# A change to a kernel

A Trainium2 kernel in raw Bass. Each change is traced through the code before it is run; then its result is given, and at the end why.

## The inputs

From the reference program:

~~~python
kernel_name = 'mk_perceiver_d1_seqx_r2_0f4abe'
~~~

The reference program's inputs, by name, type and shape:

~~~text
x: float32 [16, 64, 512]
ctx_1024: float32 [16, 512, 512]
L0_xattn_Wq: float32 [512, 512]
L0_xattn_bq: float32 [512]
L0_xattn_Wk: float32 [512, 512]
L0_xattn_bk: float32 [512]
L0_xattn_Wv: float32 [512, 512]
L0_xattn_bv: float32 [512]
L0_attn_x_proj_w: float32 [1024, 512]
L0_attn_dt_proj_w: float32 [1024, 512]
L0_attn_dt_proj_b: float32 [1024]
L0_attn_A_log: float32 [1024, 16]
L0_attn_D: float32 [1024]
L0_attn_B_proj_w: float32 [16, 512]
L0_attn_C_proj_w: float32 [16, 512]
L0_attn_conv_w: float32 [1024, 1, 4]
L0_attn_conv_b: float32 [1024]
L0_attn_out_proj_w: float32 [512, 1024]
L0_ffn_gate_weight: float32 [16, 512]
L0_ffn_e_bias: float32 [16]
L0_ffn_gate_proj: float32 [16, 256, 512]
L0_ffn_up_proj: float32 [16, 256, 512]
L0_ffn_down_proj: float32 [16, 512, 256]
~~~

## The kernel

This version passes the check below. Parts that the changes do not touch are left out, as marked.

~~~python
from contextlib import ExitStack
import concourse.bass as bass
from concourse import mybir
ALU = mybir.AluOpType
ACT = mybir.ActivationFunctionType
F32 = mybir.dt.float32
I32 = mybir.dt.int32
U32 = mybir.dt.uint32
AX_X = mybir.AxisListType.X
P = 128
D = 512
DC = D // P
T = 64
NB = 16
S_CTX = 512
KEYS = S_CTX // 2
KC = KEYS // P
G = 4
GB = NB // G
GT = GB * T
NT = GT // P
NU = 2 * GB
TI = T // 2
H = 8
DH = D // H
Q = H * TI
QB = Q // P
DI = 1024
NBK = DI // P
NS = 16
SW = NBK * GT
TAPS = 4
E = 16
TOPK = 4
I = 256
IC = I // P
NG = 4
GBS = (4, 4, 4, 4)
NGR = len(GBS)
GTS = [n * T for n in GBS]
NTS = [n // P for n in GTS]
NUS = [2 * n for n in GBS]
TILE0 = [sum(NTS[:g]) for g in range(NGR)]
UNIT0 = [sum(NUS[:g]) for g in range(NGR)]
NTILES = sum(NTS)
WAVES = ((0, 1, 2), (3,))
WAVE_OF = [w for g in range(NGR) for w in range(len(WAVES)) if g in WAVES[w]]
WTILES = [[TILE0[g] + t for g in gs for t in range(NTS[g])] for gs in WAVES]
CAP = [P * len(t) for t in WTILES]
BLOCKS = [(TOPK * c + E * (P - 1)) // P for c in CAP]
BLOCK0 = [sum(BLOCKS[:w]) for w in range(len(WAVES))]
ROWS = [E * c + b * P - TOPK * c for c, b in zip(CAP, BLOCKS)]
CLEAR_ROWS = 512
CLEARS = [(w, r, min(r + CLEAR_ROWS, ROWS[w])) for w in range(len(WAVES)) for r in range(0, ROWS[w], CLEAR_ROWS)]
CLEAR_UNITS = range(8, 16)
JMAX = max(CAP) // P
NW = 3
NX = 3
REST = 10
OUT_STEP = BLOCKS[0] - REST
EPS = 1e-5
RESET = 1e30
C_BQ = 0
C_BV = C_BQ + DC
C_DTB = C_BV + DC
C_CW = C_DTB + NBK
C_CB = C_CW + NBK * TAPS
C_D = C_CB + NBK
C_A = C_D + NBK
C_BK = C_A + NBK * NS
C_EB = C_BK + DC * H
C_T4 = C_EB + E
C_T16 = C_T4 + NG * NG
C_ID = C_T16 + E * E
C_END = C_ID + P
LEAD, TAIL, PRE = 4, 2, 2
LN_AFTER = 3
SCAN_PARTS = 4
STATS_UNIT = 3
def unit_states(g, k):
    n = NS - LEAD - TAIL - 2
    return list(range(LEAD + k * n // NUS[g + 1], LEAD + (k + 1) * n // NUS[g + 1]))
def scan_parts(q):
    n0 = 2 * SCAN_PARTS
    return [(n // SCAN_PARTS, n % SCAN_PARTS) for n in range(n0, NS * SCAN_PARTS)
            if (n - n0) * (BLOCKS[0] + 1 - REST) // (NS * SCAN_PARTS - n0) - 1 == q]
# ... lines 87 to 103 left out
A_JOBS = a_jobs()
CTX_DONE = [len(A_JOBS) - A_JOBS[::-1].index(("wctx", n)) for n in range(2 * NB)]
CONV_JOBS = [A_JOBS.index(("xp", g)) for g in range(NGR)]
def perceiver_block(nc, x, ctx_t, ctx_n, wq_t, wk_w, wv_t, xp_t, dt_t, bc_t, ow_t, gate_t,
                    eg_t, eu_t, ed_t, params, bc_dram, out):
    with ExitStack() as es:
        def sb(name, cols, dtype=F32, stack=es):
            return stack.enter_context(nc.sbuf_tensor(name, [P, cols], dtype))
        def sem(name):
            return es.enter_context(nc.semaphore(name))
# ... lines 114 to 150 left out
        IO_B, IO_J, IO_C = 0, 1, 1 + JMAX
# ... lines 152 to 162 left out
        with ExitStack() as early:
# ... lines 164 to 171 left out
            XP = 2 * GB * (T + TAPS - 1)
# ... lines 173 to 180 left out
            QT_ = sb("queries_ctx", NU * DC * Q, stack=early)
            QT = [QT_[:, 0:NUS[g] * DC * Q].rearrange("p (u c q) -> p u c q", u=NUS[g], c=DC) for g in range(NGR)]
# ... lines 183 to 201 left out
        def route_buffers(c):
            n = NT * E * E
            if c < NGR - 2:
                return hs_[:, 0:n], hs_[:, n:2 * n], hs_[:, 2 * n:2 * n + 2 * TOPK * NT * E]
            return route_[:, 0:n], route_[:, n:2 * n], pick_[:, :]
        def ffn_xT(c):
            v = pp_ if c < NGR - 2 else route_
            return v[:, 1024:1024 + DC * GTS[c]].rearrange("p (c t) -> p c t", c=DC)
        xd = [nc.dram_tensor(f"dispatched_{w}", (ROWS[w], D), F32, kind="Internal").ap() for w in range(len(WAVES))]
        yd = [nc.dram_tensor(f"expert_out_{w}", (BLOCKS[w] * P, D), F32, kind="Internal").ap() for w in range(len(WAVES))]
        bank = [es.enter_context(nc.psum_tensor(f"bank{i}", [P, 512], F32)) for i in range(8)]
        X = [(bank[0], bank[1]), (bank[2], bank[3])]
# ... lines 214 to 286 left out
        QPAIRS = DC * DC // 2
        class Count:
            n = 0
        def in_phase(c):
            return c < NGR - 2
        block = es.enter_context(nc.Block())
        @block.sync
        def _(sp):
            def load_ctx_t(n):
                if n < 2 * NB:
                    if n >= 2:
                        sp.wait_ge(s_full, n - 1)
                    sp.dma_start(ctxT[n % 2], ctx_t[n // 2, n % 2].rearrange("(c p) k -> p c k", p=P))\
                      .then_inc(ctxT_in[n % 2], 16)
            def load_ctx_n(n):
                if n < 2 * NB:
                    if n >= 2:
                        sp.wait_ge(a_full, CTX_DONE[n - 2])
                    rows = ctx_n[n // 2].rearrange("(j p two) d -> two p j d", p=P, two=2)
                    sp.dma_start(ctxN[n % 2], rows[n % 2]).then_inc(ctxN_in[n % 2], 16)
            def load_proj(g):
                sp.wait_ge(x1_rdy, g + 1)
                sp.dma_start(dtw, dt_t.rearrange("(c p) n -> p c n", p=P)).then_inc(dtw_in, 16)
                sp.dma_start(xp, xp_t.rearrange("(c p) n -> p c n", p=P)).then_inc(xpw_in, 16)
            def bc_of(g):
                n = 2 * NS * P
                v = bc_dram.rearrange("g s t -> (g s t)")[TILE0[g] * n:(TILE0[g] + NTS[g]) * n]
                return v.rearrange("(s t) -> s t", t=GTS[g])
            def store_bc(g):
                sp.wait_ge(bc_rdy, g + 1)
                sp.dma_start(bc_of(g), bcT[g]).then_inc(bc_out, 16)
                sp.wait_ge(bc_out, 16 * (g + 1))
            def load_bc(k):
                if k >= 2:
                    sp.wait_ge(step_done, k - 1)
                g = k // NS
                src = bc_of(g).rearrange("(w s) t -> s w t", w=2)[k % NS]
                sp.dma_start(bcs[k % 2][:, 0:2 * GTS[g]].rearrange("p (w t) -> p w t", w=2),
                             src.unsqueeze(0).to_broadcast([P, 2, GTS[g]])).then_inc(bc_in[k % 2], 16)
            def expert_of(w, j):
                sp.wait_ge(tab_rdy, w + 1)
                return sp.value_load(tabs[w][j:j + 1, 0:1], min_val=0, max_val=E - 1)
            def load_gate_up(w, j):
                q = BLOCK0[w] + j
                e = expert_of(w, j)
                if q >= NW:
                    sp.wait_ge(gu_full, q - NW + 1)
                for p, t in enumerate((eg_t, eu_t)):
                    sp.dma_start(wb_[q % NW][:, p * DC * I:(p + 1) * DC * I],
                                 t[bass.DynSlice(e, 1)].rearrange("o (p c) i -> p (o c i)", p=P)).then_inc(gu_in[q % NW], 16)
            def load_down(w, j):
                q = BLOCK0[w] + j
                e = expert_of(w, j)
                if q >= NW:
                    sp.wait_ge(y_full, q - NW + 1)
                sp.dma_start(wb_[q % NW][:, 2 * DC * I:],
                             ed_t[bass.DynSlice(e, 1)].rearrange("o (p c) d -> p (o c d)", p=P)).then_inc(dn_in[q % NW], 16)
            def load_block_x(w, j):
                q = BLOCK0[w] + j
                sp.wait_ge(tab_rdy, w + 1)
                row = sp.value_load(tabs[w][j:j + 1, 1:2], min_val=0, max_val=ROWS[w] - P)
                if j == 0:
                    sp.wait_ge(dispatched, 16 * TOPK * sum(len(WTILES[v]) for v in range(w + 1)))
                if q >= NX:
                    sp.wait_ge(xt_full, q - NX + 1)
                sp.dma_start(xb[q % NX], xd[w][bass.DynSlice(row, P)]).then_inc(xb_in[q % NX], 16)
            def store_block_y(w, j):
                q = BLOCK0[w] + j
                sp.wait_ge(y_rdy, q + 1)
                sp.dma_start(yd[w][j * P:(j + 1) * P], yb[q % NX]).then_inc(yb_out[q % NX], 16)
            def store_out(n, t):
                sp.wait_ge(comb_done, n + 1)
                sp.dma_start(out[t * P:(t + 1) * P], xs[:, t, :]).then_inc(out_done, 16)
            sp.dma_start(par[:, :], params).then_inc(par_in, 16)
            x_v = x.rearrange("(n p) d -> p n d", p=P)
            sp.dma_start(xs[:, 0:NTS[0], :], x_v[:, 0:NTS[0], :]).then_inc(x_in, 16)
            sp.dma_start(wq, wq_t.rearrange("(c p) e -> p c e", p=P)).then_inc(wq_in, 16)
            sp.dma_start(wkt, wk_w.rearrange("(c p) e -> p c e", p=P)).then_inc(wk_in, 16)
            load_ctx_t(0)
            load_ctx_t(1)
            load_ctx_n(0)
            sp.dma_start(wv, wv_t.rearrange("(c p) e -> p c e", p=P)).then_inc(wv_in, 16)
            sp.dma_start(xs[:, NTS[0]:, :], x_v[:, NTS[0]:, :]).then_inc(xr_in, 16)
            sp.dma_start(bcw, bc_t.rearrange("(c p) e -> p c e", p=P)).then_inc(sw_in, 16)
            sp.dma_start(gwt, gate_t.rearrange("(c p) e -> p c e", p=P)).then_inc(sw_in, 16)
            sp.dma_start(ow, ow_t.rearrange("(k p) d -> p k d", p=P)).then_inc(ow_in, 16)
            for n in range(1, NUS[0] + 1):
                load_ctx_t(n + 1)
                load_ctx_n(n)
            load_proj(0)
            store_bc(0)
            load_bc(0)
            load_bc(1)
            for g in range(NGR - 1):
                for s in range(LEAD):
                    load_bc(g * NS + s + 2)
                for k in range(NUS[g + 1]):
                    n = UNIT0[g + 1] + k + 1
                    load_ctx_t(n + 1)
                    load_ctx_n(n)
                    for s in unit_states(g, k):
                        load_bc(g * NS + s + 2)
                for s in range(NS - TAIL, NS):
                    load_bc(g * NS + s)
                load_proj(g + 1)
                store_bc(g + 1)
                load_bc((g + 1) * NS)
                load_bc((g + 1) * NS + 1)
            sp.wait_ge(ys_rdy, NGR)
            load_bc((NGR - 1) * NS + 2)
            load_bc((NGR - 1) * NS + 3)
            for w in range(len(WAVES)):
                n = BLOCKS[w]
                if w == 0:
                    for j in range(NW):
                        load_gate_up(w, j)
                        load_down(w, j)
                    for j in range(NX):
                        load_block_x(w, j)
                for j in range(-2, n + 1):
                    if 0 <= j + 2 < n - NX:
                        load_block_x(w, j + 2 + NX)
                    if 0 <= j + 1 < n - NW:
                        load_gate_up(w, j + 1 + NW)
                    elif 0 <= j + 1 < n and w == 0:
                        load_gate_up(1, j + 1 + NW - n)
                    if 0 <= j - 1 < n - NW:
                        load_down(w, j - 1 + NW)
                    elif 0 <= j - 1 and w == 0:
                        load_down(1, j - 1 + NW - n)
                    if 0 <= j - 1:
                        store_block_y(w, j - 1)
                    if w == 0 and j == n - 2:
                        for i in range(NX):
                            load_block_x(1, i)
                    if w == 0:
                        for state, part in scan_parts(j - 1):
                            if part == SCAN_PARTS - 1 and state + 2 < NS:
                                load_bc((NGR - 1) * NS + state + 2)
                    elif j % 2 == 0 and (j - 6) // 2 in range(len(WTILES[0])):
                        store_out((j - 6) // 2, WTILES[0][(j - 6) // 2])
            for i, t in enumerate(WTILES[1]):
                store_out(len(WTILES[0]) + i, t)
            sp.wait_ge(out_done, 16 * NTILES)
        @block.tensor
        def _(pe):
            ja, jd, norms = Count(), Count(), Count()
            ha = {}
            def job_a():
                if ja.n >= 2:
                    pe.wait_ge(a_free, ja.n - 1)
                ja.n += 1
                return bank[6 + (ja.n - 1) % 2]
            def job_d():
                if jd.n >= 2:
                    pe.wait_ge(d_free, jd.n - 1)
                jd.n += 1
                return bank[4 + (jd.n - 1) % 2]
            def transposes(src, n):
                per = 512 // (n * P)
                for c0 in range(0, DC, per):
                    b = job_a()
                    for c in range(per):
                        for t in range(n):
                            mm = pe.transpose(b[:, (c * n + t) * P:(c * n + t + 1) * P],
                                              src[:, t, (c0 + c) * P:(c0 + c + 1) * P], ident)
                    mm.then_inc(a_full, 1)
            def norm_transposes(first, n):
                norms.n += 1
                pe.wait_ge(nrm_rdy, norms.n)
                transposes(nrm[:, first:first + n, :], n)
            def ffn_logits(c):
                n = NTS[c]
                fxT = ffn_xT(c)
                pe.wait_ge(fx_rdy, c + 1)
                transposes(fx[:, 0:n, :], n)
                b = job_a()
                pe.wait_ge(fxt_rdy, c + 1)
                for t in range(n):
                    for k in range(DC):
                        mm = pe.matmul(b[:, t * E:(t + 1) * E], fxT[:, k, t * P:(t + 1) * P], gwt[:, k, :],
                                       start=(k == 0), stop=(k == DC - 1))
                mm.then_inc(a_full, 1)
            def positions(c):
                w = WAVE_OF[c]
                at = lambda t: mask_[:, t * E:(t + 1) * E]
                if c == 0:
                    pe.wait_ge(cst_rdy, 1)
                pe.wait_ge(mask_rdy, c + 1)
                b = job_a()
                for t in range(NTS[c]):
                    o = b[:, t * E:(t + 1) * E]
                    before = [v for v in WTILES[w] if v < TILE0[c] + t]
                    for v in before:
                        pe.matmul(o, ones8[:, :].to_broadcast([P, P]), at(v), start=(v == before[0]), stop=False)
                    mm = pe.matmul(o, tri_[:, :], at(TILE0[c] + t), start=not before, stop=True)
                mm.then_inc(a_full, 1)
                if c == WAVES[w][-1]:
                    b = job_a()
                    for v in WTILES[w]:
                        mm = pe.matmul(b[:, 0:E], ones8[:, :].to_broadcast([P, P]), at(v), start=(v == WTILES[w][0]), stop=(v == WTILES[w][-1]))
                    mm.then_inc(a_full, 1)
            def attn_prep(g):
                if g == 0:
                    pe.wait_ge(wq_in, 16)
                pe.wait_ge(a_free, ja.n)
                for m in range(DC):
                    b = job_a()
                    for c in range(DC):
                        mm = pe.matmul(b[:, 0:GTS[g]], wq[:, c, m * P:(m + 1) * P], xT[g][:, c, :],
                                       start=(c == 0), stop=(c == DC - 1))
                    mm.then_inc(a_full, 1)
                pe.wait_ge(a_free, ja.n)
                b = job_d()
                for m in range(DC):
                    mm = pe.matmul(b[0:H, 0:GTS[g]], par[:, C_BK + m * H:C_BK + (m + 1) * H], qT[g][:, m, :],
                                   start=(m == 0), stop=(m == DC - 1))
                mm.then_inc(d_full, 1)
                if g >= 2:
                    ffn_logits(g - 2)
                if g == 0:
                    pe.wait_ge(wk_in, 16)
                gt = GTS[g]
                for c in range(DC):
                    for mp in range(DC // 2):
# ... lines 512 to 556 left out
            def attention(g):
                attn_prep(g)
                scores(g, 0)
                for k in range(NUS[g]):
# ... lines 561 to 565 left out
                    if k == 1 and g >= 2:
                        positions(g - 2)
                    probs_t(n)
                weighted_ctx(UNIT0[g] + NUS[g] - 1)
# ... lines 570 to 586 left out
            def projections(g):
                gt = GTS[g]
                if g == 0:
                    pe.wait_ge(sw_in, 32)
                pe.wait_ge(a_free, ja.n)
                b = job_a()
                for c in range(DC):
                    mm = pe.matmul(b[0:2 * NS, 0:gt], bcw[:, c, :], xT[g][:, c, :], start=(c == 0), stop=(c == DC - 1))
                mm.then_inc(a_full, 1)
                for w, landed in ((dtw, dtw_in), (xp, xpw_in)):
                    pe.wait_ge(landed, 16 * (g + 1))
                    for k in range(0, NBK, 2):
                        b = job_a()
                        for kk in range(2):
                            for c in range(DC):
                                mm = pe.matmul(b[:, kk * gt:(kk + 1) * gt], w[:, c, (k + kk) * P:(k + kk + 1) * P],
                                               xT[g][:, c, :], start=(c == 0), stop=(c == DC - 1))
                        mm.then_inc(a_full, 1)
# ... lines 605 to 650 left out
            def experts(w):
                q0, n = BLOCK0[w], BLOCKS[w]
                pe.wait_ge(d_free, jd.n)
                for j in range(-2, n + 1):
                    if j + 2 < n:
                        block_x_t(q0 + j + 2)
                    if 0 <= j + 1 < n:
                        gate_up(q0 + j + 1)
                    if 0 <= j - 1:
                        down(q0 + j - 1)
                    if 0 <= j < n:
                        hidden_t(q0 + j)
                    if w == 0 and j == OUT_STEP:
                        pe.wait_ge(y_rdy, OUT_STEP)
                        out_proj(NGR - 1)
                    if w == 0 and j == OUT_STEP + 1:
                        ffn_logits(NGR - 1)
                    if w == 0 and j == OUT_STEP + 3:
                        positions(NGR - 1)
            pe.wait_ge(par_in, 16)
            pe.wait_ge(ones_rdy, 1)
# ... lines 672 to 683 left out
            ffn_logits(NGR - 2)
            positions(NGR - 2)
            experts(0)
            experts(1)
        @block.scalar
        def _(act):
            ja, chain, norms = Count(), Count(), Count()
            def step(ins):
                chain.n += 1
                ins.then_inc(act_step, 1)
                act.wait_ge(act_step, chain.n)
            def job_a():
                ja.n += 1
                act.wait_ge(a_full, ja.n)
                return bank[6 + (ja.n - 1) % 2]
            def norm_std(n, var=mv_, std=rstd, first=0):
                norms.n += 1
                act.wait_ge(var_rdy, norms.n)
                v = var[:, :].rearrange("p (n k) -> p n k", k=2)
                act.activation(std[:, first:first + n], v[:, first:first + n, 1], ACT.Sqrt, bias=epsc[:, 0:1])\
                   .then_inc(std_rdy, 1)
# ... lines 705 to 710 left out
            def ffn_logits(c):
                n = NTS[c]
                norm_copy(ffn_xT(c), n)
                act.wait_ge(a_free, ja.n)
                act.nop().then_inc(fxt_rdy, 1)
                b = job_a()
                if c:
                    act.wait_ge(mask_rdy, c)
                act.activation(lgs[:, 0:n * E], b[:, 0:n * E], ACT.Exp, scale=-1.0).then_inc(a_free, 1)
                act.wait_ge(a_free, ja.n)
                act.nop().then_inc(lg_rdy, 1)
            def positions(c):
                n = NTS[c]
                b = job_a()
                if c:
                    act.wait_ge(slot_rdy, c)
                act.activation(pos[:, 0:n * E], b[:, 0:n * E], ACT.Copy).then_inc(a_free, 1)
                act.wait_ge(a_free, ja.n)
                act.nop().then_inc(pos_rdy, 1)
                if c == WAVES[WAVE_OF[c]][-1]:
                    b = job_a()
                    if WAVE_OF[c]:
                        act.wait_ge(tab_rdy, WAVE_OF[c])
                    act.activation(cnt[:, :], b[:, 0:E], ACT.Copy).then_inc(a_free, 1)
                    act.wait_ge(a_free, ja.n)
                    act.nop().then_inc(cnt_rdy, 1)
# ... lines 737 to 775 left out
            def keep_ctx(g, k):
                for half in range(2):
                    b = job_a()
                    act.activation(QT[g][:, k, 2 * half:2 * half + 2, :].rearrange("p c q -> p (c q)"), b[:, :], ACT.Copy)\
                       .then_inc(a_free, 1)
# ... lines 781 to 786 left out
            def attn_end(g):
                for m in range(DC):
                    b = job_a()
                    o = qT[g][:, m, :].rearrange("p (b i two) -> p b i two", two=2, i=TI)
                    act.activation(o, b[:, 0:GTS[g]].rearrange("p (b two i) -> p b i two", two=2, i=TI), ACT.Identity,
                                   bias=par[:, C_BV + m:C_BV + m + 1]).then_inc(a_free, 1)
# ... lines 793 to 823 left out
            def softplus_ln(g):
                act.wait_ge(act_step, chain.n)
                act.activation(sp_tmp[g], sp_tmp[g], ACT.Ln, bias=1.0).then_inc(sp_rdy, 1)
            def silu(g):
                act.wait_ge(conv_done, (g + 1) * NBK // 2)
                act.activation(th_tmp[g], u_s[g], ACT.Tanh, scale=0.5).then_inc(tanh_rdy, 1)
            def y_start(g):
                act.wait_ge(dl_rdy, g + 1)
                if g > 0:
                    act.wait_ge(d_full, sum(1 + n for n in NTS[:g + 1]) + sum(NTS[:g]))
                for k in range(NBK):
                    ins = act.activation(acc[g][:, k, :], th_tmp[g][:, k * GTS[g]:(k + 1) * GTS[g]], ACT.Copy,
                                         scale=par[:, C_D + k:C_D + k + 1])
                ins.then_inc(ys_rdy, 1)
                act.wait_ge(ys_rdy, g + 1)
            def scan_decay(g, j, first=0, end=NBK):
                n = g * NS + j
                gt = GTS[g]
                if j == 0 and first == 0:
                    act.wait_ge(dl_rdy, g + 1)
                if n >= 2 and first == 0:
                    act.wait_ge(scan_rd, n - 1)
                for k in range(first, end):
                    c = C_A + k * NS + j
                    ins = act.activation(dA[n % 2][:, k * gt:(k + 1) * gt], dlt[g][:, k, :], ACT.Exp,
                                         scale=par[:, c:c + 1])
                if end == NBK:
                    ins.then_inc(da_rdy, 1)
            def attention_units(g):
                for k in range(NUS[g]):
                    n = UNIT0[g] + k
                    now = [s + 2 for s in unit_states(g - 1, k)] if g > 0 else []
                    if n == STATS_UNIT:
                        norm_std(NTILES - NTS[0], mv1_, rstd1, NTS[0])
                    exps(n)
                    if now:
                        scan_decay(g - 1, now[0], 0, NBK // 2)
                    normalise(n)
                    if k >= 1:
                        keep_ctx(g, k - 1)
                    if k == 1 and g >= 2:
                        positions(g - 2)
                    if now:
                        scan_decay(g - 1, now[0], NBK // 2)
                    copy_probs(n)
                    for s in now[1:]:
                        scan_decay(g - 1, s)
                keep_ctx(g, NUS[g] - 1)
            def projections(g):
                late = list(range(NS - TAIL + 1, NS)) if g > 0 else []
                norm_std(NTS[g])
                norm_copy(xT[g], NTS[g])
                proj_bc(g)
                for k in range(0, NBK, 2):
                    proj_dt(g, k)
                    if late:
                        scan_decay(g - 1, late.pop(0))
                assert not late
                for k in range(0, NBK, 2):
                    proj_x(g, k)
                    if k == 0:
                        softplus_exp(g)
                    if k == 2 * (LN_AFTER - 1):
                        softplus_ln(g)
                silu(g)
                if g + 1 < NGR:
                    norm_copy(xT[g + 1], NTS[g + 1])
            def block_x_t(q):
                act.wait_ge(xt_full, q + 1)
                act.activation(xbT[q % 2].rearrange("p c t -> p (c t)"), bank[q % 2][:, :], ACT.Copy).then_inc(xt_rdy, 1)
            def gate_tanh(q):
                act.wait_ge(gu_full, q + 1)
                act.activation(hid[q % 2], bank[2 + q % 2][:, 0:I], ACT.Tanh, scale=0.5).then_inc(th_rdy, 1)
            def keep_y(q):
                act.wait_ge(y_full, q + 1)
                if q >= NX:
                    act.wait_ge(yb_out[q % NX], 16 * (q // NX))
                act.activation(yb[q % NX], bank[4 + q % 2][:, :], ACT.Copy).then_inc(y_rdy, 1)
            def hidden_t(q):
                b = job_a()
                act.activation(hidT[q % 2].rearrange("p c t -> p (c t)"), b[:, 0:I], ACT.Copy).then_inc(a_free, 1)
            def experts(w):
                q0, n = BLOCK0[w], BLOCKS[w]
                for j in range(-2, n + 1):
                    if j + 2 < n:
                        block_x_t(q0 + j + 2)
                    if 0 <= j + 1 < n:
                        gate_tanh(q0 + j + 1)
                    if 0 <= j - 1:
                        keep_y(q0 + j - 1)
                    if 0 <= j < n:
                        hidden_t(q0 + j)
                    if w == 0 and j == OUT_STEP:
                        norm_std(NTS[NGR - 1])
                    if w == 0 and j == OUT_STEP + 1:
                        ffn_logits(NGR - 1)
                    if w == 0 and j == OUT_STEP + 3:
                        positions(NGR - 1)
                    if w == 0:
                        for state, part in scan_parts(j):
                            if part == 1 and state + 2 < NS:
                                scan_decay(NGR - 1, state + 2)
            act.wait_ge(par_in, 16)
            act.activation(par[:, C_A:C_A + NBK * NS], par[:, C_A:C_A + NBK * NS], ACT.Exp).then_inc(aexp, 1)
            act.wait_ge(ones_rdy, 1)
            norm_std(NTS[0], mv1_, rstd1)
            norm_copy(xT[0], NTS[0])
            attn_prep(0)
            attention_units(0)
            attn_end(0)
            projections(0)
            for g in range(NGR - 1):
                scan_decay(g, 0)
                scan_decay(g, 1)
                y_start(g)
                if g > 0:
                    norm_std(NTS[g - 1])
                attn_prep(g + 1)
                attention_units(g + 1)
                scan_decay(g, NS - TAIL)
                attn_end(g + 1)
                projections(g + 1)
            scan_decay(NGR - 1, 0)
            scan_decay(NGR - 1, 1)
            y_start(NGR - 1)
            norm_std(NTS[NGR - 2])
            ffn_logits(NGR - 2)
            scan_decay(NGR - 1, 2)
            scan_decay(NGR - 1, 3)
            positions(NGR - 2)
            experts(0)
            experts(1)
        @block.vector
        def _(dve):
            jd, chain, norms, stats = Count(), Count(), Count(), Count()
            def step(ins):
                chain.n += 1
                ins.then_inc(dve_step, 1)
                dve.wait_ge(dve_step, chain.n)
            def job_d():
                jd.n += 1
                dve.wait_ge(d_full, jd.n)
                return bank[4 + (jd.n - 1) % 2]
            def norm_stats(tile0, n, var=mv_, std=rstd, first=0):
                for t in range(n):
                    step(dve.bn_stats(st_[:, 6 * t:6 * t + 6], xs[:, tile0 + t, :]))
                for t in range(n):
                    ins = dve.bn_aggr(var[:, 2 * (first + t):2 * (first + t) + 2], st_[:, 6 * t:6 * t + 6])
                stats.n += 1
                ins.then_inc(var_rdy, 1)
                dve.wait_ge(std_rdy, stats.n)
                step(dve.reciprocal(std[:, first:first + n], std[:, first:first + n]))
            def norm_apply(tile0, n, slot, var=mv_, std=rstd, first=0):
                for t in range(n):
                    q = first + t
                    ins = dve.tensor_scalar(nrm[:, slot + t, :], xs[:, tile0 + t, :], var[:, 2 * q:2 * q + 1],
                                            std[:, q:q + 1], ALU.subtract, ALU.mult)
                norms.n += 1
                ins.then_inc(nrm_rdy, 1)
                dve.wait_ge(nrm_rdy, norms.n)
            def norm(g):
                norm_stats(TILE0[g], NTS[g])
                norm_apply(TILE0[g], NTS[g], 0)
            def ffn_norm(c):
                norm_stats(TILE0[c], NTS[c])
                if c:
                    dve.wait_ge(dispatched, 16 * TOPK * TILE0[c])
                else:
                    dve.wait_ge(cleared, 16 * len(CLEARS))
                for t in range(NTS[c]):
                    ins = dve.tensor_scalar(fx[:, t, :], xs[:, TILE0[c] + t, :], mv_[:, 2 * t:2 * t + 1],
                                            rstd[:, t:t + 1], ALU.subtract, ALU.mult)
                ins.then_inc(fx_rdy, 1)
                dve.wait_ge(fx_rdy, c + 1)
            def key_bias(g):
                b = job_d()
                dve.wait_ge(bc_out, 16 * g) if g else None
                v = b[0:H, 0:GTS[g]].rearrange("p (u i) -> p u i", u=NUS[g]).unsqueeze(2).to_broadcast([H, NUS[g], H, TI])
                m = ident[0:H, 0:H].unsqueeze(1).unsqueeze(3).to_broadcast([H, NUS[g], H, TI])
                dve.tensor_tensor(sb8[g], v, m, ALU.mult).then_inc(d_free, 1)
                dve.wait_ge(d_free, jd.n)
                dve.nop().then_inc(sb8_rdy, 1)
            def neg_max(n):
                dve.wait_ge(s_full, n + 1)
                dve.tensor_reduce(nmax[:, n % 2 * QB:(n % 2 + 1) * QB],
                                  bank[n % 2][:, :].rearrange("p (b k) -> p b k", b=QB), AX_X, ALU.max,
                                  negate=True).then_inc(nm_rdy, 1)
            def add_tiles(g):
                for t in range(NTS[g]):
                    b = job_d()
                    tile = xs[:, TILE0[g] + t, :]
                    dve.tensor_tensor(tile, tile, b[:, :], ALU.add).then_inc(d_free, 1)
                dve.wait_ge(d_free, jd.n)
            def conv_pads(g):
                for s in range(2):
                    ins = dve.memset(xi[g][s][:, :, 0:TAPS - 1], 0.0)
                ins.then_inc(pad_rdy, 1)
            def conv(g, k0):
                n = g * NBK // 2 + k0 // 2
                dve.wait_ge(a_free, CONV_JOBS[g] + k0 // 2 + 1)
                for q in range(TAPS - 1):
                    for kk in range(2):
                        k = k0 + kk
                        v = u[g][:, k, :].rearrange("p (b t) -> p b t", t=T)
                        w = par[:, C_CW + k * TAPS + q:C_CW + k * TAPS + q + 1]
                        src = xi[g][n % 2][:, kk * GBS[g]:(kk + 1) * GBS[g], q:q + T]
                        ins = dve.scalar_tensor_tensor(out=v, in0=src, scalar=w, in1=v, op0=ALU.mult, op1=ALU.add)
                    if q < TAPS - 2:
                        step(ins)
                ins.then_inc(conv_done, 1)
            def scan_inputs(g):
                d = del_s[g]
                dve.wait_ge(sp_rdy, g + 1)
                step(dve.scalar_tensor_tensor(out=d, in0=d, scalar=0.0, in1=sp_tmp[g], op0=ALU.max, op1=ALU.add))
                dve.wait_ge(tanh_rdy, g + 1)
                step(dve.scalar_tensor_tensor(out=th_tmp[g], in0=th_tmp[g], scalar=1.0, in1=u_s[g],
                                              op0=ALU.add, op1=ALU.mult))
                step(dve.scalar_tensor_tensor(out=u_s[g], in0=th_tmp[g], scalar=0.5, in1=d,
                                              op0=ALU.mult, op1=ALU.mult))
                first = d.rearrange("p (m t) -> p m t", t=T)[:, :, 0:1]
                dve.memset(first, RESET).then_inc(dl_rdy, 1)
                dve.wait_ge(dl_rdy, g + 1)
            def invert_sums(n):
                dve.wait_ge(p_exp, n + 1)
                rs = rsum[:, n % 2 * QB:(n % 2 + 1) * QB]
                dve.reciprocal(rs, rs).then_inc(sum_rdy, 1)
            def scan_step(g, j, parts=range(SCAN_PARTS)):
                n = g * NS + j
                gt = GTS[g]
                sw = NBK * gt
                h = hs_[:, 0:sw]
                h3 = h.rearrange("p (k t) -> p k t", k=NBK)
                bs, cs = (bcs[n % 2][:, w * gt:(w + 1) * gt].unsqueeze(1).to_broadcast([P, NBK, gt]) for w in range(2))
                if 0 in parts:
                    dve.wait_ge(bc_in[n % 2], 16 * (n // 2 + 1))
                    step(dve.tensor_tensor(h3, u[g], bs, ALU.mult))
                if 1 in parts:
                    dve.wait_ge(da_rdy, n + 1)
                    dve.tensor_tensor_scan(h, dA[n % 2][:, 0:sw], h, 0.0, ALU.mult, ALU.add).then_inc(scan_rd, 1)
                    dve.wait_ge(scan_rd, n + 1)
                if 2 in parts:
                    step(dve.tensor_tensor(h3, h3, cs, ALU.mult))
                if 3 in parts:
                    if j == 0:
                        dve.wait_ge(ys_rdy, g + 1)
                    dve.tensor_tensor(acc_[:, 0:sw], acc_[:, 0:sw], h, ALU.add).then_inc(step_done, 1)
                    dve.wait_ge(step_done, n + 1)
# ... lines 1071 to 1086 left out
            def route(c):
                nt = NTS[c]
                n = nt * E
                lg, s_, f_ = (v[:, 0:n] for v in (lgs, sc, sfc))
                r_ = rank_[:, TILE0[c] * E:TILE0[c] * E + n]
                tie4, tie16 = par[:, C_T4:C_T4 + NG * NG], par[:, C_T16:C_T16 + E * E]
                eb = par[:, C_EB:C_EB + E].unsqueeze(1).to_broadcast([P, nt, E])
                dve.wait_ge(lg_rdy, c + 1)
                step(dve.tensor_scalar(s_, lg, 1.0, None, ALU.add))
                step(dve.reciprocal(s_, s_))
                tiles = lambda v: v.rearrange("p (t e) -> p t e", t=nt)
                step(dve.tensor_tensor(tiles(f_), tiles(s_), eb, ALU.add))
                f = f_.rearrange("p (r k) -> p r k", k=E // NG)
                m = [gs[:, k * nt * NG:(k + 1) * nt * NG] for k in range(4)]
                x0, x1, x2, x3 = (f[:, :, k] for k in range(4))
                dve.tensor_tensor(m[0], x0, x1, ALU.max)
                dve.tensor_tensor(m[1], x2, x3, ALU.max)
                dve.tensor_tensor(m[2], x0, x1, ALU.add)
                step(dve.tensor_tensor(m[3], x2, x3, ALU.add))
                step(dve.tensor_tensor(m[0], m[0], m[1], ALU.add))
                step(dve.tensor_tensor(m[2], m[2], m[3], ALU.max))
                step(dve.tensor_tensor(m[0], m[0], m[2], ALU.max))
                rank(m[1], tiles(m[0]), NG, tie4, c)
                step(dve.tensor_scalar(m[1], m[1], 2.0, None, ALU.is_lt))
                step(dve.tensor_tensor(f, f, m[1].unsqueeze(2).to_broadcast([P, nt * NG, E // NG]), ALU.mult))
                rank(r_, tiles(f_), E, tie16, c)
                mask = mask_[:, TILE0[c] * E:TILE0[c] * E + n]
                dve.tensor_scalar(mask, r_, float(TOPK), None, ALU.is_lt).then_inc(mask_rdy, 1)
                dve.wait_ge(mask_rdy, c + 1)
                step(dve.tensor_tensor(s_, s_, mask, ALU.mult))
                den = gs[:, 0:nt]
                step(dve.tensor_reduce(den, tiles(s_), AX_X, ALU.add))
                step(dve.tensor_scalar(den, den, 1e-20, None, ALU.add))
                step(dve.reciprocal(den, den))
                step(dve.tensor_scalar(den, den, 0.5, None, ALU.mult))
                step(dve.tensor_tensor(tiles(s_), tiles(s_), den.unsqueeze(2).to_broadcast([P, nt, E]), ALU.mult))
            def slots(c):
                nt, w = NTS[c], WAVE_OF[c]
                n = nt * E
                tiles = lambda v: v[:, 0:n].rearrange("p (t e) -> p t e", t=nt)
                rnk = rank_[:, TILE0[c] * E:TILE0[c] * E + n]
                start = iota[:, IO_C + w * E:IO_C + (w + 1) * E].unsqueeze(1).to_broadcast([P, nt, E])
                pick_c = route_buffers(c)[2]
                pick = [pick_c[:, v * TOPK * n:(v + 1) * TOPK * n].rearrange("p (t k e) -> p t k e", t=nt, k=TOPK) for v in range(2)]
                for k in range(TOPK):
                    dve.scalar_tensor_tensor(out=pick[1][:, :, k, :], in0=rnk.rearrange("p (t e) -> p t e", t=nt), scalar=float(k), in1=tiles(sc),
                                             op0=ALU.is_equal, op1=ALU.mult)
                dve.wait_ge(pos_rdy, c + 1)
                step(dve.tensor_tensor(tiles(pos), tiles(pos), start, ALU.add))
                for k in range(TOPK):
                    ins = dve.scalar_tensor_tensor(out=pick[0][:, :, k, :], in0=rnk.rearrange("p (t e) -> p t e", t=nt), scalar=float(k), in1=tiles(pos),
                                                   op0=ALU.is_equal, op1=ALU.mult)
                step(ins)
                at = slice(TILE0[c] * TOPK, (TILE0[c] + nt) * TOPK)
                step(dve.tensor_reduce(slotf[:, at], pick[0].rearrange("p t k e -> p (t k) e"), AX_X, ALU.add))
                dve.tensor_reduce(wk[:, at], pick[1].rearrange("p t k e -> p (t k) e"), AX_X, ALU.add)
                dve.tensor_copy(slot[:, at], slotf[:, at]).then_inc(slot_rdy, 1)
                dve.wait_ge(slot_rdy, c + 1)
            def block_table(w):
                nblk, base, last, le = (tab_[:, k * E:(k + 1) * E] for k in range(4))
                of, gone, row, entry = (tab_[:, 4 * E + k:4 * E + k + 1] for k in range(4))
                nj = CAP[w] // P
                pick_c = route_buffers(WAVES[w][-1])[2]
                full = pick_c[:, 0:E * nj].rearrange("p (e j) -> p e j", j=nj)
                dve.wait_ge(cnt_rdy, w + 1)
                step(dve.tensor_tensor(full, cnt[:, :].unsqueeze(2).to_broadcast([P, E, nj]),
                                       iota[:, IO_J:IO_J + nj].unsqueeze(1).to_broadcast([P, E, nj]), ALU.is_gt))
                step(dve.tensor_reduce(nblk, full, AX_X, ALU.add))
                lower = pick_c[:, 0:E * E].rearrange("p (i j) -> p i j", i=E)
                step(dve.tensor_tensor(lower, par[:, C_T16:C_T16 + E * E].rearrange("p (i j) -> p i j", i=E),
                                       nblk.unsqueeze(1).to_broadcast([P, E, E]), ALU.mult))
                step(dve.tensor_reduce(base, lower, AX_X, ALU.add))
                step(dve.tensor_tensor(last, base, nblk, ALU.add))
                b = iota[:, IO_B:IO_B + 1]
                step(dve.tensor_scalar(le, last, b, None, ALU.is_le))
                dve.tensor_reduce(of, le, AX_X, ALU.add)
                step(dve.tensor_tensor(le, le, nblk, ALU.mult))
                step(dve.tensor_reduce(gone, le, AX_X, ALU.add))
                step(dve.tensor_tensor(gone, b, gone, ALU.subtract))
                dve.tensor_scalar(row, of, float(CAP[w]), None, ALU.mult)
                step(dve.tensor_scalar(entry, of, float(E - 1), None, ALU.min))
                step(dve.scalar_tensor_tensor(out=row, in0=gone, scalar=float(P), in1=row, op0=ALU.mult, op1=ALU.add))
                dve.tensor_copy(tabs[w][:, 0:1], entry)
                dve.tensor_copy(tabs[w][:, 1:2], row).then_inc(tab_rdy, 1)
                dve.wait_ge(tab_rdy, w + 1)
            def out_slots(w):
                base, moved = tab_[:, E:2 * E], tab_[:, 2 * E:3 * E]
                t0, nt = WTILES[w][0], len(WTILES[w])
                pick = route_buffers(WAVES[w][-1])[2][:, 0:nt * TOPK * E].rearrange("p (t k e) -> p t k e", t=nt, k=TOPK)
                rnk = rank_[:, t0 * E:(t0 + nt) * E].rearrange("p (t e) -> p t e", t=nt)
                at = slice(t0 * TOPK, (t0 + nt) * TOPK)
                step(dve.scalar_tensor_tensor(out=moved, in0=base, scalar=float(P), in1=iota[:, IO_C + w * E:IO_C + (w + 1) * E],
                                              op0=ALU.mult, op1=ALU.subtract))
                for k in range(TOPK):
                    ins = dve.scalar_tensor_tensor(out=pick[:, :, k, :], in0=rnk, scalar=float(k),
                                                   in1=moved.unsqueeze(1).to_broadcast([P, nt, E]), op0=ALU.is_equal, op1=ALU.mult)
                step(ins)
                far = tab_[:, 4 * E + 4:4 * E + 4 + nt * TOPK]
                step(dve.tensor_reduce(far, pick.rearrange("p t k e -> p (t k) e"), AX_X, ALU.add))
                step(dve.tensor_tensor(slotf[:, at], slotf[:, at], far, ALU.add))
                dve.tensor_copy(yslot[:, at], slotf[:, at]).then_inc(yslot_rdy, 1)
                dve.wait_ge(yslot_rdy, w + 1)
            def hidden(q):
                b = bank[2 + q % 2]
                dve.wait_ge(th_rdy, q + 1)
                o = hid[q % 2]
                step(dve.scalar_tensor_tensor(out=o, in0=o, scalar=1.0, in1=b[:, 0:I], op0=ALU.add, op1=ALU.mult))
                dve.tensor_tensor(o, o, b[:, I:2 * I], ALU.mult).then_inc(h_rdy, 1)
            def combine(n, t):
                dve.wait_ge(yg_in[n % 2], 16 * TOPK * (n // 2 + 1))
                tile = xs[:, t, :]
                for k in range(TOPK):
                    c = t * TOPK + k
                    ins = dve.scalar_tensor_tensor(out=tile, in0=yg_[n % 2][:, k, :], scalar=wk[:, c:c + 1], in1=tile,
                                                   op0=ALU.mult, op1=ALU.add)
                    if k < TOPK - 1:
                        step(ins)
                ins.then_inc(comb_done, 1)
            dve.memset(epsc[:, :], EPS)
            dve.memset(hs_[:, 0:P], 1.0)
            dve.memset(ones8[:, :], 1.0).then_inc(ones_rdy, 1)
            dve.memset(fx_[:, :], 0.0).then_inc(zero_rdy, 1)
            conv_pads(0)
            dve.wait_ge(par_in, 16)
            step(dve.tensor_scalar(par[:, C_BQ:C_BQ + DC], par[:, C_BQ:C_BQ + DC], DH ** -0.5, None, ALU.mult))
            step(dve.tensor_scalar(par[:, C_D:C_D + NBK], par[:, C_D:C_D + NBK], 0.5, None, ALU.mult))
            dve.wait_ge(aexp, 1)
            step(dve.tensor_scalar(par[:, C_A:C_A + NBK * NS], par[:, C_A:C_A + NBK * NS], -1.0, None, ALU.mult))
            dve.wait_ge(x_in, 16)
            norm_stats(0, NTS[0], mv1_, rstd1)
            norm_apply(0, NTS[0], 0, mv1_, rstd1)
            key_bias(0)
            for k in range(NUS[0]):
                if k == STATS_UNIT:
                    dve.wait_ge(xr_in, 16)
                    norm_stats(NTS[0], NTILES - NTS[0], mv1_, rstd1, NTS[0])
                neg_max(k)
                invert_sums(k)
            add_tiles(0)
            dve.nop().then_inc(x1_rdy, 1)
            conv_pads(0)
            norm(0)
            norm_apply(TILE0[1], NTS[1], NT, mv1_, rstd1, TILE0[1])
            for k in range(0, NBK, 2):
                conv(0, k)
            scan_inputs(0)
            dve.wait_ge(cst_rdy, 1)
            step(dve.tensor_copy(iota[:, :], iota_i[:, :]))
            scan_step(0, 0)
            for g in range(NGR - 1):
                for s in range(LEAD):
                    if s == LEAD - 2:
                        key_bias(g + 1)
                    if s > 0:
                        scan_step(g, s)
                    if s == 1 and g >= 1:
                        route(g - 1)
                for k in range(NUS[g + 1]):
                    n = UNIT0[g + 1] + k
                    now = unit_states(g, k)
                    if now:
                        scan_step(g, now[0], parts=(0,))
                    neg_max(n)
                    if now:
                        scan_step(g, now[0], parts=(1,))
                    invert_sums(n)
                    if now:
                        scan_step(g, now[0], parts=(2, 3))
                    for s in now[1:]:
                        scan_step(g, s)
                    if k == 1 and g >= 1:
                        slots(g - 1)
                        if g - 1 == WAVES[0][-1]:
                            block_table(0)
                            out_slots(0)
                late = list(range(NS - TAIL - 2, NS))
                for s in range(TAIL):
                    scan_step(g, late.pop(0))
                add_tiles(g + 1)
                dve.nop().then_inc(x1_rdy, 1)
                conv_pads(g + 1)
                norm(g + 1)
                if g + 2 < NGR:
                    norm_apply(TILE0[g + 2], NTS[g + 2], NT, mv1_, rstd1, TILE0[g + 2])
                for s in range(PRE):
                    scan_step(g, late.pop(0))
                for k in range(0, NBK, 2):
                    conv(g + 1, k)
                scan_inputs(g + 1)
                scan_step(g + 1, 0, parts=(0, 1, 2))
                add_tiles(g)
                ffn_norm(g)
                scan_step(g + 1, 0, parts=(3,))
            scan_step(NGR - 1, 1)
            route(NGR - 2)
            slots(NGR - 2)
            block_table(0)
            out_slots(0)
            for w in range(len(WAVES)):
                q0, n = BLOCK0[w], BLOCKS[w]
                for j in range(-1, n):
                    if j + 1 < n:
                        hidden(q0 + j + 1)
                    if w == 0:
                        for state, part in scan_parts(j):
                            scan_step(NGR - 1, state, parts=(part,))
                        if j == OUT_STEP:
                            add_tiles(NGR - 1)
                            ffn_norm(NGR - 1)
                        if j == OUT_STEP + 1:
                            route(NGR - 1)
                        if j == OUT_STEP + 3:
                            slots(NGR - 1)
                            block_table(1)
                            out_slots(1)
                    elif j >= 2 and j % 2 == 0 and (j - 2) // 2 in range(len(WTILES[0])):
                        combine((j - 2) // 2, WTILES[0][(j - 2) // 2])
            for i, t in enumerate(WTILES[1]):
                combine(len(WTILES[0]) + i, t)
        @block.gpsimd
        def _(pool):
            pool.iota(iota_i[:, IO_B:IO_B + 1], [[1, 1]], base=0, channel_multiplier=1)
            pool.iota(iota_i[:, IO_J:IO_J + JMAX], [[P, JMAX]], base=0, channel_multiplier=0)
            for w in range(len(WAVES)):
                pool.iota(iota_i[:, IO_C + w * E:IO_C + (w + 1) * E], [[CAP[w], E]], base=0, channel_multiplier=0)
            pool.wait_ge(ones_rdy, 1)
            pool.affine_select(tri_[:, :], hs_[:, 0:P], [[1, P]], ALU.is_gt, 0.0, base=0, channel_multiplier=-1)\
                .then_inc(cst_rdy, 1)
            pool.wait_ge(zero_rdy, 1)
            for i, (w, first, end) in enumerate(CLEARS):
                n = CLEAR_UNITS[i * len(CLEAR_UNITS) // len(CLEARS)]
                pool.wait_ge(s_full, n)
                v = xd[w][first:end].rearrange("(p r) d -> p r d", p=P)
                pool.dma_start(v, fx_[:, 0:D].unsqueeze(1).to_broadcast([P, (end - first) // P, D])).then_inc(cleared, 16)
            pool.wait_ge(cleared, 16 * len(CLEARS))
            def dispatch(c):
                pool.wait_ge(slot_rdy, c + 1)
                for t in range(NTS[c]):
                    for k in range(TOPK):
                        i = (TILE0[c] + t) * TOPK + k
                        pool.indirect_dma_start(xd[WAVE_OF[c]], bass.IndirectOffsetOnAxis(slot[:, i:i + 1].bitcast(U32), 0),
                                                fx[:, t, :], None).then_inc(dispatched, 16)
            def collect(n, w, t):
                if n >= 2:
                    pool.wait_ge(comb_done, n - 1)
                for k in range(TOPK):
                    i = t * TOPK + k
                    pool.indirect_dma_start(yg_[n % 2][:, k, :], None, yd[w],
                                            bass.IndirectOffsetOnAxis(yslot[:, i:i + 1].bitcast(U32), 0))\
                        .then_inc(yg_in[n % 2], 16)
            for c in range(NGR):
                dispatch(c)
            for w in range(len(WAVES)):
                end = BLOCK0[w] + BLOCKS[w]
                pool.wait_ge(yslot_rdy, w + 1)
                for s in range(NX):
                    pool.wait_ge(yb_out[s], 16 * len(range(s, end, NX)))
                for i, t in enumerate(WTILES[w]):
                    collect(w * len(WTILES[0]) + i, w, t)
def kernel(**inputs):
    import numpy as np
    import concourse.bacc as bacc
    from concourse.bass_utils import run_bass_kernel_spmd
    a = {k: np.asarray(v) for k, v in inputs.items()}
    def cols(v, n):
        return v.reshape(n, P, -1).transpose(1, 0, 2).reshape(P, -1)
    bk = np.zeros((P, DC, H), np.float32)
    for m in range(DC):
        for hh in range(2):
            bk[hh * DH:(hh + 1) * DH, m, 2 * m + hh] = a["L0_xattn_bk"][m * P + hh * DH:m * P + (hh + 1) * DH]
    tie = [np.broadcast_to(np.tril(np.ones((n, n), np.float32), -1).reshape(1, -1), (P, n * n)) for n in (NG, E)]
    params = np.concatenate([
        cols(a["L0_xattn_bq"], DC), cols(a["L0_xattn_bv"], DC), cols(a["L0_attn_dt_proj_b"], NBK),
        cols(a["L0_attn_conv_w"], NBK), cols(a["L0_attn_conv_b"], NBK), cols(a["L0_attn_D"], NBK),
        cols(a["L0_attn_A_log"], NBK), bk.reshape(P, -1),
        np.broadcast_to(a["L0_ffn_e_bias"].reshape(1, -1), (P, E)), tie[0], tie[1], np.eye(P, dtype=np.float32)], axis=1)
    ctx = a["ctx_1024"]
    data = {
        "x": a["x"].reshape(G * GT, D),
        "ctx_t": ctx.reshape(NB, KEYS, 2, D).transpose(0, 2, 3, 1),
        "ctx_n": ctx,
        "wq_t": a["L0_xattn_Wq"].T, "wk": a["L0_xattn_Wk"], "wv_t": a["L0_xattn_Wv"].T,
        "xp_t": a["L0_attn_x_proj_w"].T, "dt_t": a["L0_attn_dt_proj_w"].T,
        "bc_t": np.concatenate([a["L0_attn_B_proj_w"], a["L0_attn_C_proj_w"]], axis=0).T,
        "ow_t": a["L0_attn_out_proj_w"].T, "gate_t": a["L0_ffn_gate_weight"].T,
        "eg_t": a["L0_ffn_gate_proj"].transpose(0, 2, 1), "eu_t": a["L0_ffn_up_proj"].transpose(0, 2, 1),
        "ed_t": a["L0_ffn_down_proj"].transpose(0, 2, 1),
        "params": params,
    }
    nc = bacc.Bacc("TRN2", target_bir_lowering=False, num_devices=1)
    arrays, args = {}, []
    for name, v in data.items():
        v = np.ascontiguousarray(v)
        arrays[f"in_{name}"] = v
        args.append(nc.dram_tensor(f"in_{name}", v.shape, F32, kind="ExternalInput").ap())
    args.append(nc.dram_tensor("bc_scratch", (G, 2 * NS, GT), F32, kind="Internal").ap())
    args.append(nc.dram_tensor("out_0", (G * GT, D), F32, kind="ExternalOutput").ap())
    perceiver_block(nc, *args)
    r = run_bass_kernel_spmd(nc, [arrays], core_ids=[0])
    return r.results[0]["out_0"].reshape(NB, T, D)
~~~

## The check

Each version is built for the chip and then run in the instruction-level simulator with its race detector on. The run must end, and the outputs must be finite and agree with the reference within bounds. A version can fail by a data race, a semaphore race, a deadlock, NaN or inf, wrong values, a read of memory that it has not written, or a refusal by the build. The simulator fills memory that was never written with NaN and refuses most reads of bytes that still belong to an earlier tile.

## Change 1, to the kernel above

~~~diff
--- before.py
+++ after.py
@@ -394,7 +394,6 @@
                 load_bc((g + 1) * NS + 1)
             sp.wait_ge(ys_rdy, NGR)
             load_bc((NGR - 1) * NS + 2)
-            load_bc((NGR - 1) * NS + 3)
             for w in range(len(WAVES)):
                 n = BLOCKS[w]
                 if w == 0:
@@ -403,6 +402,7 @@
                         load_down(w, j)
                     for j in range(NX):
                         load_block_x(w, j)
+                    load_bc((NGR - 1) * NS + 3)
                 for j in range(-2, n + 1):
                     if 0 <= j + 2 < n - NX:
                         load_block_x(w, j + 2 + NX)
@@ -944,13 +944,13 @@
                 attn_end(g + 1)
                 projections(g + 1)
             scan_decay(NGR - 1, 0)
+            norm_std(NTS[NGR - 2])
             scan_decay(NGR - 1, 1)
             y_start(NGR - 1)
-            norm_std(NTS[NGR - 2])
             ffn_logits(NGR - 2)
             scan_decay(NGR - 1, 2)
+            positions(NGR - 2)
             scan_decay(NGR - 1, 3)
-            positions(NGR - 2)
             experts(0)
             experts(1)
         @block.vector
@@ -1273,14 +1273,18 @@
                 for k in range(0, NBK, 2):
                     conv(g + 1, k)
                 scan_inputs(g + 1)
-                scan_step(g + 1, 0, parts=(0, 1, 2))
+                if g + 1 < NGR - 1:
+                    scan_step(g + 1, 0, parts=(0, 1, 2))
                 add_tiles(g)
                 ffn_norm(g)
-                scan_step(g + 1, 0, parts=(3,))
-            scan_step(NGR - 1, 1)
+                if g + 1 < NGR - 1:
+                    scan_step(g + 1, 0, parts=(3,))
+            scan_step(NGR - 1, 0)
             route(NGR - 2)
+            scan_step(NGR - 1, 1, parts=(0,))
             slots(NGR - 2)
             block_table(0)
+            scan_step(NGR - 1, 1, parts=(1, 2, 3))
             out_slots(0)
             for w in range(len(WAVES)):
                 q0, n = BLOCK0[w], BLOCKS[w]
~~~

### Trace

1. The hunks, with NGR = 4, NS = 16, so the last group is g = 3 and its scan states are n = 48 + j.
- Hunks 1 and 2, SP: `load_bc(51)` moves from before the wave loop to after the first `load_gate_up`, `load_down` and `load_block_x` calls of wave 0. It touches `bcs[1]`, `bc_in[1]`, `step_done`.
- Hunk 3, ACT: `norm_std(NTS[2])` moves ahead of `scan_decay(3, 1)` and `y_start(3)`; `positions(2)` moves ahead of `scan_decay(3, 3)`. It touches `var_rdy`, `std_rdy`, `scan_rd`, `da_rdy`, `dA`, `pos_rdy`, `cnt_rdy`.
- Hunk 4, DVE: state 48 moves after `ffn_norm(2)`; state 49 is split round `slots(2)` and `block_table(0)`. It touches `hs_`, `acc_`, `route_`, `pick_`, `scan_rd`, `step_done`, `tab_rdy`.

2. New orders.
- ACT: decay48, `norm_std`, decay49, `y_start(3)`, `ffn_logits(2)`, decay50, `positions(2)`, decay51, experts.
- DVE: `add_tiles(2)`, `ffn_norm(2)`, state 48, `route(2)`, state 49 part 0, `slots(2)`, `block_table(0)`, state 49 parts 1 to 3, `out_slots(0)`.
- Waits from `act.wait_ge(scan_rd, n - 1)`: decay48 needs 47, decay49 48, decay50 49, decay51 50.
- `scan_rd` becomes n + 1 at part 1 of state n, and `step_done` becomes n + 1 at part 3.

3. Is there a cycle? Running the streams by hand:
- decay48 needs `dl_rdy` 4 from `scan_inputs(3)` and `scan_rd` 47; both come before `add_tiles(2)`.
- `norm_std` needs `var_rdy` from `ffn_norm(2)`, after `add_tiles(2)`, which waits on `d_full` from PE `out_proj(2)`. The order of `norm_std` calls is unchanged, so the counts match.
- decay49 needs `scan_rd` 48 from state 47, already done. `y_start(3)` waits on `d_full >= 12 + 6 = 18`, which includes `out_proj(2)`, and raises `ys_rdy` to 4.
- State 48 needs `bc_in[0]` 400, `da_rdy` 49, `ys_rdy` 4: all available. It gives `scan_rd` 49, `step_done` 49.
- `ffn_logits(2)` needs `fx_rdy` 3, set before state 48, and gives `lg_rdy` 3 for `route(2)`, which gives `mask_rdy` 3.
- decay50 passes at 49. `positions(2)` gives `pos_rdy` 3 and `cnt_rdy` 1 without needing state 49, so `slots(2)` and `block_table(0)` run.
- Parts 1 to 3 of state 49 need `da_rdy` 50, set by decay49, and release decay51. In the old ACT order decay51 would have blocked `positions(2)`; the swap removes that cycle.
`out_proj` and the PE main lines are left out; ACT's job order toward PE is unchanged.

4. SP. `load_bc(50)` waits on `step_done` 49, from state 48, which needs only load 48. `expert_of` waits on `tab_rdy` 1; `block_table(0)` needs load 49 (part 0), issued earlier. `load_block_x(0, 0)` waits on `dispatched >= 16*4*6 = 384`, given after `slot_rdy` 3. `load_bc(51)` then waits on `step_done` 50, which needs nothing more from SP. Each `bc_in` slot keeps one DMA in flight, so its counts 416 for loads 50 and 51 are unambiguous.

5. `dA` reuse. decay50 overwrites `dA[0]` after `scan_rd` 49, the scan of state 48; decay51 overwrites `dA[1]` after 50. Both readers are complete.

6. Does routing overwrite `hs_` in the middle of state 49? `route_buffers(2)`: `2 < NGR - 2` is false, so it returns `route_` and `pick_`. `slots(2)` and `block_table(0)` use `pick_`; the part 0 product in `hs_` survives. `ffn_xT(2)` lies in `route_`. The allocations and `rank` are left out.

7. `acc_` and `th_tmp`. `y_start(3)` writes `acc[3]` after `d_full` 18; part 3 of state 48 waits on `ys_rdy` 4. `add_tiles(2)` and `ffn_norm(2)` touch `xs`, `st_`, `mv_`, `rstd`, `fx`, none of them scan buffers by name. `fx` is guarded by `dispatched >= 64*TILE0[2] = 256`.

8. DVE neighbours. Every scan part ends in `step` or a wait on its own semaphore. `scan_inputs`, `ffn_norm`, `route`, `slots` and `block_table` each end the same way. The Trainium skill, "VectorE: DVE Perf Modes", warns that a same-engine read after write needs a semaphore; each new boundary has one.

9. The moved `norm_std` writes `rstd` on ACT. The last DVE readers, in `norm(3)`, ended with `dve.wait_ge(nrm_rdy, norms.n)` before `var_rdy` rises. Its ACT neighbours write `dA` only. For `pos`, `act.wait_ge(slot_rdy, c)` is unchanged.

10. `bcs[1]`: load 51 overwrites what part 2 of state 49 reads; `sp.wait_ge(step_done, k - 1)` with 50 follows part 3. `out_slots(0)` reads `base` in `tab_`, which the scan does not write.

11. No cycle, race or new operand turned up. The riskiest new access is `hs_` held across `slots(2)` and `block_table(0)`, closed by `if c < NGR - 2` in `route_buffers`. The residual risk is aliasing in the omitted allocations. The version should pass.

Verdict before the run: it passes the check (chance of passing: 88 in 100).

### Result

The version passed the check. It also gave the right result on a Trainium2 chip.

## Why change 1 passed

A near version deadlocked:

~~~text
DeadlockException: Deadlock detected!
simulate(): machine quiescent with 37 timeline(s) still parked — deadlock:
  core 0 I-10244: parked on SemWait { wait: SyncWait { sync_type: semaphore, id: 172, ant_name: Some("positions_ready"), wait_mode: sem_ge_imm, wait_value: Some(3), wait_reg: None }, receive_overhead_ns: 7 }
  core 0 I-11032: parked on SemWait { wait: SyncWait { sync_type: semaphore, id: 174, ant_name: Some("slots_ready"), wait_mode: sem_ge_imm, wait_value: Some(3), wait_reg: None }, receive_overhead_ns: 8 }
[cut]
~~~

From that version to this one:

~~~diff
--- before.py
+++ after.py
@@ -395,5 +395,4 @@
             sp.wait_ge(ys_rdy, NGR)
             load_bc((NGR - 1) * NS + 2)
-            load_bc((NGR - 1) * NS + 3)
             for w in range(len(WAVES)):
                 n = BLOCKS[w]
@@ -404,4 +403,5 @@
                     for j in range(NX):
                         load_block_x(w, j)
+                    load_bc((NGR - 1) * NS + 3)
                 for j in range(-2, n + 1):
                     if 0 <= j + 2 < n - NX:
@@ -950,6 +950,6 @@
             ffn_logits(NGR - 2)
             scan_decay(NGR - 1, 2)
+            positions(NGR - 2)
             scan_decay(NGR - 1, 3)
-            positions(NGR - 2)
             experts(0)
             experts(1)
~~~

The tightest place is the split of state 49 (g = 3, j = 1). DVE now runs `slots(NGR - 2)` before `scan_step(NGR - 1, 1, parts=(1, 2, 3))`. `slots(2)` stops at `dve.wait_ge(pos_rdy, c + 1)`, value 3, which ACT's `positions(2)` raises. `scan_decay(NGR - 1, 3)` has n = 51 and opens with `act.wait_ge(scan_rd, n - 1)`, value 50, which comes from part 1 of state 49.

The deciding rule comes from the code: an instruction behind a wait in an engine's stream cannot run until that wait is met. `positions(NGR - 2)` must therefore stand before `scan_decay(NGR - 1, 3)`. Here it does. The decay ahead of it, n = 50, needs `scan_rd` 49, which state 48 gives before `route(2)`.

The near version kept `positions(NGR - 2)` behind `scan_decay(NGR - 1, 3)`: ACT waits for `scan_rd` 50, and DVE waits for `pos_rdy` 3 before it can give 50. The message shows I-10244 parked on `positions_ready` 3, likely that wait in `slots(2)`. It shows I-11032 parked on `slots_ready` 3, likely `dispatch(2)` on GpSimd, stuck behind it. ACT's own wait is not among the printed lines. The other line that differs, the place of `load_bc((NGR - 1) * NS + 3)` on SP, is not part of this cycle: it waits for `step_done` 50, and no printed DVE wait before part 3 of state 49 needs a later SP instruction. The original kernel was safe in the old ACT order because all of state 49 ran before `route(2)`.

The trace in hindsight. Step 3 decided it: it traced `pos_rdy` 3 against `scan_rd` 50 and named the cycle that the ACT swap removes, which matches the near version's message. The values 18, 400, 384, 416 and 256 recount correctly.

Step 3 rested on the left-out `out_proj` and PE main lines, steps 6 and 7 on the left-out allocations and `rank`. The pass under the race detector settles the aliasing doubt of step 11 for the simulator. The chip run gave the right result. Step 11 ranked `hs_` as the riskiest access; the failure that the near version's run shows is the wait cycle of step 3.

To carry over. When a change moves a semaphore increment later in one engine's stream, as with part 1 of state 49 behind `slots`, list the waits that now stand before it. Check with real values that the engine supplying them does not first wait for the moved increment.
